# A change to a kernel

A Trainium2 kernel in raw Bass. Each change is traced through the code before it is run; then its result is given, and at the end why.

## The inputs

The reference program's inputs, by name, type and shape:

~~~text
L0_attn_hidden_states: float32 [1, 1024, 512]
L0_attn_Wq_a: float32 [512, 192]
L0_attn_q_a_ln_w: float32 [192]
L0_attn_Wq_b: float32 [192, 6144]
L0_attn_Wkv_a: float32 [512, 128]
L0_attn_kv_a_ln_w: float32 [64]
L0_attn_Wkv_b: float32 [64, 8192]
L0_attn_Wo: float32 [4096, 512]
L0_ffn_weight: float32 [512, 512]
L0_ffn_bias: float32 [512]
L0_ffn_lora_A: float32 [3, 16, 512]
L0_ffn_lora_B: float32 [3, 512, 16]
L0_ffn_lora_start_indices: int32 [4]
L1_attn_wq: float32 [512, 512]
L1_attn_bq: float32 [512]
L1_attn_wk: float32 [512, 128]
L1_attn_bk: float32 [128]
L1_attn_wv: float32 [512, 128]
L1_attn_bv: float32 [128]
L1_ffn_weight: float32 [512, 512]
L2_attn_w_q: float32 [512, 512]
L2_attn_w_k: float32 [512, 512]
L2_attn_w_v: float32 [512, 512]
L2_attn_w_o: float32 [512, 512]
L2_ffn_gate_w: float32 [1376, 512]
L2_ffn_up_w: float32 [1376, 512]
L2_ffn_down_w: float32 [512, 1376]
L2_ffn_gate_scale: float32 []
L2_ffn_up_scale: float32 []
L2_ffn_down_scale: float32 []
L3_attn_w_down: float32 [128, 512]
L3_attn_b_down: float32 [128]
L3_attn_w_up: float32 [512, 128]
L3_attn_b_up: float32 [512]
L3_attn_gate1: float32 []
L3_attn_hy_in_w: float32 [552, 128]
L3_attn_hy_conv_w: float32 [288, 1, 7]
L3_attn_hy_conv_b: float32 [288]
L3_attn_hy_dt_bias: float32 [4]
L3_attn_hy_A_log: float32 [4]
L3_attn_hy_D: float32 [4]
L3_attn_hy_fcD_w: float32 [4, 256]
L3_attn_hy_norm_w: float32 [256]
L3_attn_hy_out_w: float32 [128, 256]
L3_ffn_gate_w: float32 [8, 512]
L3_ffn_base_w: float32 [512, 512]
L3_ffn_base_b: float32 [512]
L3_ffn_lora_A: float32 [8, 16, 512]
L3_ffn_lora_B: float32 [8, 512, 16]
~~~

## The kernel

This version passes the check below. Parts that the changes do not touch are left out, as marked.

~~~python
from contextlib import ExitStack
import numpy as np
import concourse.bass as bass
from concourse import mybir
P = 128
T = 1024
NT = T // P
D = 512
KC = D // P
LN_EPS = 1e-5
ALU = mybir.AluOpType
ACT = mybir.ActivationFunctionType
AX = mybir.AxisListType
# ... lines 14 to 19 left out
class Chip:
# ... lines 21 to 26 left out
        self.ident = self.sb("ident", [P, P])
# ... lines 28 to 34 left out
        self.ps = ctx.enter_context(nc.psum_tensor("ps", [P, 8, 512], F32))
        self.count = {}
        self.sems = {}
    def sb(self, name, shape, dt=F32):
        return self.ctx.enter_context(self.nc.sbuf_tensor(name, shape, dt))
# ... lines 40 to 57 left out
    s_load, _ = chip.shared("x_moved", 48)
# ... lines 59 to 70 left out
class Norms:
    GPSIMD_SUMS = (0, 1)
    def __init__(self, chip, residual, last, f_rows=None):
        self.chip, self.residual, self.last = chip, residual, last
# ... lines 75 to 82 left out
        chip.spent(ln_stats=4 * N, ln_prepared=2 * N, ln_pow=N, ln_applied=N, ln_scaled=2 * N,
                   ln_added=len(self.GPSIMD_SUMS) * residual,
                   ln_summed=(NT // 2 - len(self.GPSIMD_SUMS)) * residual)
# ... lines 86 to 90 left out
    def vector(self, dve, k):
        chip, nc = self.chip, self.chip.nc
        s_stats, s_prepared, s_scaled, s_summed = (
            chip.sem("ln_" + n) for n in ("stats", "prepared", "scaled", "summed"))
        if self.residual and k >= 2 and k - 2 not in self.GPSIMD_SUMS:
            pair = slice(2 * (k - 2), 2 * (k - 2) + 2)
# ... lines 97 to 99 left out
        for n, p in self.steps[k]:
# ... lines 101 to 105 left out
            done = self.count("stats", (n, p), 4)
# ... lines 107 to 112 left out
            pair = slice(2 * p, 2 * p + 2)
# ... lines 114 to 117 left out
    def gpsimd(self, pool):
        chip, nc = self.chip, self.chip.nc
        s_prepared, s_pow, s_applied, s_scaled, s_added = (
            chip.sem("ln_" + n) for n in ("prepared", "pow", "applied", "scaled", "added"))
        def add(p):
            pool.wait_ge(s_scaled, self.count("scaled", (0, p), 2))
            pair = slice(2 * p, 2 * p + 2)
            nc.gpsimd.tensor_tensor(chip.x[:, pair, :], chip.x[:, pair, :], chip.f[:, pair, :],
                                    ALU.add).then_inc(s_added, 1)
        for k, step in enumerate(self.steps):
            for n, p in step:
                pair = slice(2 * p, 2 * p + 2)
# ... lines 130 to 138 left out
        chip, nc = self.chip, self.chip.nc
# ... lines 140 to 151 left out
        chip = self.chip
# ... lines 153 to 159 left out
    chip.normed = True
    f_rows = chip.sem("f_rows")
    norms = Norms(chip, True, chip.last, (f_rows, chip.base("f_rows")))
    chip.spent(f_rows=NT)
    return f_rows, norms
def renorm(chip, name, add_f, loads=None):
    nc, ps, f = chip.nc, chip.ps, chip.f
    norms = None if chip.normed else Norms(chip, bool(add_f), False)
    chip.normed = False
# ... lines 169 to 203 left out
    chip.spent(ln_turned=NT)
# ... lines 205 to 222 left out
def l0_ffn(chip, add_f, W, bias, A, B, starts, want):
    nc, ps, yT = chip.nc, chip.ps, chip.yT
# ... lines 225 to 227 left out
    s_m, s_low, s_lowT = (chip.sem("l0f_" + n) for n in ("mask", "low", "lowT"))
    with ExitStack() as mem:
# ... lines 230 to 237 left out
        lowT = mem.enter_context(nc.sbuf_tensor("l0f_lowT", [NA * R, T], F32))
# ... lines 239 to 294 left out
    nc, ps, yT = chip.nc, chip.ps, chip.yT
# ... lines 296 to 365 left out
    nc, ps, yT = chip.nc, chip.ps, chip.yT
# ... lines 367 to 454 left out
def l3_attn(chip, add_f, WD, bd, WU, bu, gate, IN, conv_w, conv_b, Dh, FCD, norm_w, OUT):
    nc, ps, yT = chip.nc, chip.ps, chip.yT
    DIN, NH = 2 * P, 4
    s_pr, s_e = (chip.sem("l3a_" + n) for n in ("prepared", "gate_exp"))
    s_pe, s_act, s_dve, s_pool = (chip.sem("l3a_" + n) for n in ("pe_done", "act_done", "dve_done", "pool_done"))
    with ExitStack() as mem:
        def sb(name, shape, dt=F32):
            return mem.enter_context(nc.sbuf_tensor("l3a_" + name, shape, dt))
# ... lines 463 to 476 left out
        ones = sb("ones", [P, 2])
# ... lines 478 to 539 left out
        chip.spent(l3a_pe_done=2)
# ... lines 541 to 657 left out
def l3_ffn(chip, add_f, GT, W, bias, A, B, iota):
    nc, ps, yT = chip.nc, chip.ps, chip.yT
    E, R = 8, 16
    s_w, b_w = chip.shared("weights_loaded", 16 * 6)
    s_low, s_r, s_e, s_lw, s_t, s_lT = (
        chip.sem("l3f_" + n) for n in ("low", "route", "exp", "weighted", "turned", "lowT"))
    with ExitStack() as mem:
        def sb(name, shape, dt=F32):
            return mem.enter_context(nc.sbuf_tensor("l3f_" + name, shape, dt))
# ... lines 667 to 692 left out
        with nc.Block() as block:
            @block.tensor
            def _(pe):
# ... lines 696 to 707 left out
                for t in range(NT):
                    if t == 0:
                        pe.wait_ge(s_lT, 2)
                    bank = (6, 7, 0, 1, 2, 3, 4, 5)[t]
# ... lines 712 to 773 left out
GROUP = 4
GROUPS = HEADS // GROUP
HALVES = 2
SPAN = T // HALVES
UNITS = GROUPS * HALVES
QT = NT // HALVES
STEPS = NT * 2
PAIRS_OF_MAX = 2 * QT * 2
SLOTS = 3
RING = 2
ST_BANKS = 3
MAX_ROW = 3 * HD
EXT = MAX_ROW + 1
AHEAD = 8
# ... lines 788 to 790 left out
def rows_out(chip, name, W):
    nc, ps, f, yT = chip.nc, chip.ps, chip.f, chip.yT
    s_w, b_w = chip.shared("weights_loaded", 16)
    s_row, b_row = chip.shared("rows", NT)
    s_t, s_c = (chip.sem(name + n) for n in ("_out_turned", "_out_copied"))
# ... lines 796 to 835 left out
def split_qk(chip, name, mem, a, kv_heads, rope, add_f, q_dram, k_dram, wv, bv, vext):
    nc, ps, yT = chip.nc, chip.ps, chip.yT
    NV = kv_heads * HD
    def sb(n, shape, dt=F32):
        return mem.enter_context(nc.sbuf_tensor(f"{name}_{n}", shape, dt))
# ... lines 841 to 866 left out
    tiles = [(u, i) for u, unit in enumerate(units) for i in range(len(unit[2]))]
    s_mm, b_mm = chip.shared("sa_qk", len(tiles))
    s_high, b_high = chip.shared("sa_qk_high", len(tiles))
    s_low, b_low = chip.shared("sa_qk_low", len(tiles))
# ... lines 871 to 883 left out
    renorm(chip, name, add_f, loads=loads)
# ... lines 885 to 891 left out
    with nc.Block() as block:
        @block.tensor
        def _(pe):
            pe.wait_ge(s_w, b_w + 16 * NL)
            for u, (w, _, cols, _, M, _) in enumerate(units):
                for i, col in enumerate(cols):
                    bank = (4 * (u % 2) + 2 * i) if rope else 2 * (u % 2)
# ... lines 899 to 909 left out
        def _(act):
            n = 0
            for u, (_, b, cols, bc, M, _) in enumerate(units):
                if rope:
                    for i in range(2):
# ... lines 915 to 918 left out
                        bank = 4 * (u % 2) + 2 * i
# ... lines 920 to 973 left out
    nc, ps, f = chip.nc, chip.ps, chip.f
# ... lines 975 to 985 left out
def attend(chip, name, mem, kv_heads, q_dram, k_dram, wv, bv, vext):
    nc, ps, f = chip.nc, chip.ps, chip.f
# ... lines 988 to 990 left out
    def sb(n, shape, dt=F32):
        return mem.enter_context(nc.sbuf_tensor(f"{name}_{n}", shape, dt))
# ... lines 993 to 995 left out
    prob = sb("prob", [P, 4, GROUP, SPAN])
    osb = sb("osb", [P, SPAN])
    mx = sb("mx", [P, 2, 2, 2, QT, 2])
    mcol = sb("mcol", [P, 4 * QT])
    mrow = sb("mrow", [4 * QT, P], F32R)
# ... lines 1001 to 1007 left out
    s_mm, b_mm = chip.shared("sa_max_scores", UNITS * PAIRS_OF_MAX)
    s_red, b_red = chip.shared("sa_reduced", UNITS * PAIRS_OF_MAX)
    s_neg, b_neg = chip.shared("sa_negated", UNITS)
    s_mt, b_mt = chip.shared("sa_max_turned", UNITS)
    s_mrow, b_mrow = chip.shared("sa_max_rows", UNITS)
    s_st, b_st = chip.shared("sa_scores", UNITS * STEPS)
    s_exp, b_exp = chip.shared("sa_exps", 2 * UNITS * STEPS)
# ... lines 1015 to 1044 left out
    def banks(job):
        first = ST_BANKS + 2 * (ring_of[job] % RING)
# ... lines 1047 to 1060 left out
    def place(m):
        u, i = divmod(m, PAIRS_OF_MAX)
        p, rest = divmod(i, QT * 2)
# ... lines 1064 to 1077 left out
    with nc.Block() as block:
        @block.sync
        def _(sp):
            def load(g):
                s, slot = loaded[g % SLOTS][0], g % SLOTS
                for hf in range(2):
                    heads = slice(g * GROUP + hf, (g + 1) * GROUP, 2)
                    sp.dma_start(q_bits[64 * hf:64 * hf + 2 * HD, slot, :, :], q_dram[:, heads, :]).then_inc(s, 16)
                    sp.dma_start(q_bits[64 * hf + 2 * HD:64 * hf + 3 * HD, slot, :, :], q_dram[0:HD, heads, :]).then_inc(s, 16)
                    if not OWN_KEYS:
                        heads = slice(g, g + 1)
# ... lines 1089 to 1113 left out
        def _(pe):
            def max_pair(m):
                u, p, t, c = place(m)
                g, half = divmod(u, HALVES)
                slot, qt = g % SLOTS, half * QT + t
# ... lines 1119 to 1124 left out
                    mm = nc.tensor.matmul(banks(("pair", m))[:, hf, :], q[rows, slot, p, qt * P:(qt + 1) * P],
                                          k[rows, slot, p % KP, 512 * c:512 * c + 512], start=True, stop=True)
# ... lines 1127 to 1138 left out
            def scores(at):
# ... lines 1140 to 1150 left out
            def pv(u, j, c):
# ... lines 1152 to 1193 left out
        def _(act):
            def max_out(u):
# ... lines 1196 to 1199 left out
                nc.scalar.copy(mrow[:], banks(("turn", u))[0:4 * QT, 0, 0:P]).then_inc(s_mrow, 1)
            def o_out(n):
                act.wait_ge(s_pv, b_pv + NT * (n + 1))
                nc.scalar.copy(osb[:], O).then_inc(s_oev, 1)
            if bv is None:
                for t in range(NT):
                    act.wait_ge(s_v, b_v + t + 1)
                    nc.scalar.copy(vext[:, t, :, 0:HD], v_rows(t)).then_inc(s_vout, 1)
            max_out(0)
            for at in range(TOTAL):
                u, j, p = step_of(at)
                act.wait_ge(s_st, b_st + at + 1)
# ... lines 1212 to 1214 left out
                for hf in range(2):
                    nc.scalar.activation(prob[:, j % 4, 2 * p + hf, :], st(at, hf), ACT.Exp,
                                         scale=SCALE).then_inc(s_exp, 1)
# ... lines 1218 to 1224 left out
        def _(dve):
            def v_out(t):
                dve.wait_ge(s_v, b_v + t + 1)
                nc.vector.tensor_tensor(vext[:, t, :, 0:HD], v_rows(t), bv[:].rearrange("p (h e) -> p h e", e=HD),
                                        ALU.add).then_inc(s_vout, 1)
            def reduce_pair(m):
                u, p, t, c = place(m)
                dve.wait_ge(s_mm, b_mm + m + 1)
                nc.vector.tensor_reduce(mx[:, u % 2, :, p, t, c], banks(("pair", m)), AX.X, ALU.max).then_inc(s_red, 1)
                if (m + 1) % PAIRS_OF_MAX == 0:
                    dve.wait_ge(s_red, b_red + m + 1)
                    nc.vector.tensor_reduce(mcol[:], mx[:, u % 2].rearrange("p a b t c -> p (a b t) c"), AX.X, ALU.max,
                                            negate=True).then_inc(s_neg, 1)
            def finish(n):
                g, half = divmod(n, HALVES)
                dve.wait_ge(s_ot, b_ot + n + 1)
                both = banks(("out", n))[:, 0, :].rearrange("p (t h e) -> p t h e", h=GROUP, e=2 * HD)
                nc.vector.reciprocal(rden[:, n % 2], both[:, :, :, HD]).then_inc(s_rd, 1)
                dve.wait_ge(s_rd, b_rd + n + 1)
                rows = f[:, half * QT:(half + 1) * QT, g * GROUP * HD:(g + 1) * GROUP * HD]
                nc.vector.tensor_tensor(rows.rearrange("p t (h e) -> p t h e", e=HD), both[:, :, :, 0:HD],
                                        rden[:, n % 2].unsqueeze(3).broadcast_to([P, QT, GROUP, HD]),
                                        ALU.mult).then_inc(s_out, 1)
            for m in max_at[-1]:
                reduce_pair(m)
                if bv is not None and m % 2 == 0 and 0 < m <= PAIRS_OF_MAX:
                    v_out(m // 2 - 1)
            for at in range(TOTAL):
# ... lines 1253 to 1255 left out
                if n is not None:
                    finish(n)
            finish(UNITS - 1)
# ... lines 1259 to 1263 left out
MAX_CHUNKS = []
for _qt in range(NT):
    if _qt < 4:
        MAX_CHUNKS.append((_qt, 0, P * (_qt + 1), P * _qt))
    else:
        MAX_CHUNKS.append((_qt, 0, 512, None))
        MAX_CHUNKS.append((_qt, 1, P * (_qt - 3), P * (_qt - 4)))
NMAX = len(MAX_CHUNKS)
def l0_attn(chip, add_f, a):
    nc, ps = chip.nc, chip.ps
# ... lines 1274 to 1276 left out
    with ExitStack() as mem:
        k_high = mem.enter_context(nc.sbuf_tensor("l0a_k_high", [P, T], F32R))
        k_low = mem.enter_context(nc.sbuf_tensor("l0a_k_low", [P, T], F32R))
# ... lines 1280 to 1284 left out
        with ExitStack() as both:
# ... lines 1286 to 1288 left out
            with ExitStack() as parts:
                pe_high, pe_low, pe_rest = (
                    parts.enter_context(nc.sbuf_tensor("l0a_" + n, [P, MLA_HEADS * ROPE], F32R))
                    for n in ("pe_high", "pe_low", "pe_rest"))
                with ExitStack() as temp:
                    latents(chip, temp, add_f, a, qT0, qT1, kT, k_high, k_low, cext, pe_high, pe_low, pe_rest)
                with ExitStack() as temp:
                    mla_queries(chip, temp, a, qT0, qT1, pe_high, pe_low, pe_rest, q_dram, wo, q32, s_q, h, cext)
            with ExitStack() as temp:
                mla_heads(chip, temp, h, k_high, k_low, q_dram, q32, s_q, o_dram, s_in, s_stored)
# ... lines 1299 to 1303 left out
        s_high, s_low, s_used = (chip.sem("l0a_" + n) for n in ("high_parts", "low_parts", "pair_used"))
        s_row, b_row = chip.shared("rows", NT)
        s_f, norms = stage_norms(chip)
        with nc.Block() as block:
            @block.sync
            def _(sp):
                for i in range(3, PAIRS):
                    sp.wait_ge(s_low, 2 * (i - 3) + 1)
# ... lines 1312 to 1316 left out
            def _(pe):
                def product(t, i, last):
                    rows = slice(t * P, (t + 1) * P)
                    for k, (oo, ww) in enumerate(((o_high, w_high), (o_low, w_high), (o_high, w_low))):
                        mm = nc.tensor.matmul(ps[:, t, :], oo[:, i % 2, rows], ww[:, i % 2, :],
                                              start=i == 0 and k == 0, stop=last and k == 2)
                    return mm
                for i in range(PAIRS - 2):
                    pe.wait_ge(s_low, 2 * i + 2)
# ... lines 1326 to 1328 left out
                pe.wait_ge(s_low, 2 * PAIRS)
# ... lines 1330 to 1333 left out
            def _(act):
                for i in range(PAIRS):
# ... lines 1336 to 1338 left out
                    nc.scalar.copy(o_high[:, i % 2, :], o[:, i % 3, :]).then_inc(s_high, 1)
                    nc.scalar.copy(w_high[:, i % 2, :], wo[:, i, :]).then_inc(s_high, 1)
# ... lines 1341 to 1345 left out
            def _(dve):
                for i in range(PAIRS):
                    dve.wait_ge(s_high, 2 * i + 1)
                    nc.vector.tensor_tensor(o_low[:, i % 2, :], o[:, i % 3, :], o_high[:, i % 2, :],
                                            ALU.subtract).then_inc(s_low, 1)
                    dve.wait_ge(s_high, 2 * i + 2)
                    nc.vector.tensor_tensor(w_low[:, i % 2, :], wo[:, i, :], w_high[:, i % 2, :],
                                            ALU.subtract).then_inc(s_low, 1)
# ... lines 1354 to 1360 left out
def latents(chip, mem, add_f, a, qT0, qT1, kT, k_high, k_low, cext, pe_high, pe_low, pe_rest):
    nc, ps, yT = chip.nc, chip.ps, chip.yT
    NW = Q_RANK + KV_RANK + ROPE
    def sb(n, shape, dt=F32):
        return mem.enter_context(nc.sbuf_tensor("l0a_" + n, shape, dt))
# ... lines 1366 to 1377 left out
    s_mm, s_sq, s_ms, s_rs, s_qn, s_kf, s_rt, s_z, s_t, s_c = (
# ... lines 1379 to 1393 left out
    with nc.Block() as block:
        @block.tensor
        def _(pe):
            pe.wait_ge(s_w, b_w + 80)
            for t in range(NT):
# ... lines 1399 to 1401 left out
                mm.then_inc(s_mm, 1)
# ... lines 1403 to 1405 left out
            for b in range(3):
                for t in range(NT):
                    src = kf[:, t, :] if b == 2 else qn[:, t, b * P:(b + 1) * P]
                    mm = nc.tensor.transpose(ps[:, 2 * b + t // 4, (t % 4) * P:(t % 4 + 1) * P], src, chip.ident[:])
                mm.then_inc(s_t, 1)
        @block.scalar
        def _(act):
            act.wait_ge(s_pe_in, 32)
            nc.scalar.copy(pe_high[:], pe0[:]).then_inc(s_pe_high, 1)
            nc.scalar.copy(pe_rest[0:64, :], pe1[:]).then_inc(s_pe_high, 1)
            for t in range(NT):
                act.wait_ge(s_mm, t + 1)
# ... lines 1418 to 1433 left out
            nc.scalar.copy(k_high[:], kT).then_inc(s_c, 1)
# ... lines 1435 to 1442 left out
        def _(dve):
# ... lines 1444 to 1448 left out
            dve.wait_ge(s_mm, NT)
# ... lines 1450 to 1452 left out
            for k, (x, y) in enumerate(((ra, cos), (rb, sin), (ra, sin), (rb, cos))):
                nc.vector.tensor_tensor(tmp[:, k], x, y[:], ALU.mult).then_inc(s_rt, 1)
            dve.wait_ge(s_rt, 4)
            nc.vector.tensor_tensor(kf[:, :, KV_RANK:KV_RANK + HALF], tmp[:, 0], tmp[:, 1], ALU.subtract).then_inc(s_kf, 1)
            nc.vector.tensor_tensor(kf[:, :, KV_RANK + HALF:P], tmp[:, 2], tmp[:, 3], ALU.add).then_inc(s_kf, 1)
            for k, n in enumerate((Q_RANK, KV_RANK)):
                nc.vector.tensor_scalar(ms[:, k, :], ss[:, k, :], 1.0 / n, RMS_EPS, ALU.mult, ALU.add).then_inc(s_ms, 1)
            dve.wait_ge(s_rs, 1)
            for t in range(NT):
                dve.wait_ge(s_qn, t + 1)
                nc.vector.scalar_tensor_tensor(out=kf[:, t, 0:KV_RANK], in0=ps[:, t, Q_RANK:Q_RANK + KV_RANK],
                                               scalar=rs[:, 1, t:t + 1], in1=wkv[:], op0=ALU.mult,
                                               op1=ALU.mult).then_inc(s_kf, 1)
# ... lines 1466 to 1470 left out
            dve.wait_ge(s_c, 1)
            nc.vector.tensor_tensor(k_low[:], kT, k_high[:], ALU.subtract)
class HeadTiles:
    CV = KV_RANK + 2
    def __init__(self, nc, mem):
# ... lines 1476 to 1486 stand in the diff
    def sb(n, shape, dt=F32):
        return mem.enter_context(nc.sbuf_tensor("l0q_" + n, shape, dt))
    SLOTS = 3
    spare = chip.f[:].rearrange("p t d -> p (t d)")
    cos, sin = spare[:, 2 * T:3 * T], sb("sin", [P, T])
# ... lines 1492 to 1499 left out
    s_st = [chip.sem(f"l0q_stored{i}") for i in range(2)]
    s_c, s_hq = chip.sem("l0q_tables"), chip.sem("l0q_heads_high")
# ... lines 1502 to 1514 left out
    with nc.Block() as block:
        @block.sync
        def _(sp):
# ... lines 1518 to 1525 left out
            def store(p):
                two = q_dram[2 * p:2 * p + 2]
                sp.wait_ge(s_act, 6 * p + 8)
                for i in range(2):
                    sp.dma_start(two[i, 0:KV_RANK, :], q_lat[64 * i:64 * i + 64, p % 2, :]).then_inc(s_st[p % 2], 16)
                sp.wait_ge(s_pool, 2 * p + 2)
                for i in range(2):
                    sp.dma_start(two[i, KV_RANK:P, :], q_pe[64 * i:64 * i + 64, p % 2, :]).then_inc(s_st[p % 2], 16)
            load(0)
            for i in range(2):
                sp.dma_start(cos[64 * i:64 * i + 64, :], a["l0a_cosT"]).then_inc(s_c, 16)
                sp.dma_start(sin[64 * i:64 * i + 64, :], a["l0a_sinT"]).then_inc(s_c, 16)
# ... lines 1538 to 1544 stand in the diff
                    sp.wait_ge(s_st[0], 64)
                    for i in range(2):
                        sp.dma_start(q32[:, i, :], q_dram[i]).then_inc(s_q[i], 16)
                if p + SLOTS < PAIRS:
                    sp.wait_ge(s_pe, vo_at(p))
                    load(p + SLOTS)
            for i in range(2):
                sp.wait_ge(s_st[i], 64 * (PAIRS // 2))
        @block.tensor
        def _(pe):
# ... lines 1555 to 1562 left out
            def project(banks, high, low, rest):
                for c in range(2):
# ... lines 1565 to 1568 left out
                    nc.tensor.matmul(banks[:, c, :], rest, n_high[:, 1, cut], start=False, stop=False)
                    mm = nc.tensor.matmul(banks[:, c, :], rest, n_low[:, 1, cut], start=False, stop=True)
# ... lines 1571 to 1574 left out
            for p in range(PAIRS):
                s = p % SLOTS
                pair = slice(P * p, P * p + P)
# ... lines 1578 to 1580 left out
                project(pe_banks(p), pe_high[:, pair], pe_low[:, pair], pe_rest[:, pair]).then_inc(s_pe, 1)
# ... lines 1582 to 1593 left out
        def _(act):
            def absorbed(p):
                act.wait_ge(s_pe, absorbed_at(p))
                nc.scalar.copy(ab_high[:], AB[:, 0:P]).then_inc(s_act, 1)
                nc.scalar.copy(ab_rest[0:64, :], AB[0:64, P:2 * P]).then_inc(s_act, 1)
            nc.scalar.copy(n_high[:, 0, :], qT0).then_inc(s_act, 1)
            for i in range(2):
                nc.scalar.copy(n_high[64 * i:64 * i + 64, 1, :], qT1[0:64, :]).then_inc(s_act, 1)
            absorbed(0)
            for p in range(PAIRS):
# ... lines 1604 to 1607 left out
                for i in range(2):
                    nc.scalar.copy(turned[32 * i:32 * i + 32, p % 2, :], raw[32 - 32 * i:64 - 32 * i, :]).then_inc(s_act, 1)
                act.wait_ge(s_pe, 4 * p + 3)
                if p >= 2:
                    act.wait_ge(s_st[p % 2], 64 * (p // 2))
                nc.scalar.copy(q_lat[:, p % 2, :], wide(LAT)).then_inc(s_act, 1)
# ... lines 1614 to 1616 left out
                nc.scalar.copy(wo[:, p, :], VO).then_inc(s_act, 1)
                if p in (LATE, LATE + 1):
                    i = p - LATE
                    act.wait_ge(s_q[i], 16)
                    nc.scalar.copy(heads.q_high[:, i, :], q32[:, i, :]).then_inc(s_hq, 1)
                if p == LATE + 2:
# ... lines 1623 to 1633 stand in the diff
                nc.gpsimd.tensor_tensor(turned[0:64, b, :], turned[0:64, b, :], sin[0:64, :], ALU.mult).then_inc(s_pool, 1)
                pool.wait_ge(s_pool, 2 * p + 1)
                pool.wait_ge(s_dve, 5 * p + 8)
                if p >= 2:
                    pool.wait_ge(s_st[b], 64 * (p // 2))
                nc.gpsimd.tensor_tensor(q_pe[:, b, :], straight[:, b, :], turned[:, b, :], ALU.add).then_inc(s_pool, 1)
        @block.vector
        def _(dve):
# ... lines 1642 to 1644 left out
                nc.vector.tensor_tensor(ab_rest[64:128, :], AB[0:64, P:2 * P], ab_rest[0:64, :],
                                        ALU.subtract).then_inc(s_dve, 1)
            dve.wait_ge(s_act, 1)
            nc.vector.tensor_tensor(n_low[:, 0, :], qT0, n_high[:, 0, :], ALU.subtract).then_inc(s_dve, 1)
            dve.wait_ge(s_act, 2)
            for i in range(2):
# ... lines 1651 to 1657 stand in the diff
                dve.wait_ge(s_pe, 4 * p + 2)
                if p >= 2:
                    dve.wait_ge(s_pool, 2 * p - 2)
                for i in range(2):
                    nc.vector.tensor_tensor(turned[64 + 32 * i:96 + 32 * i, b, :], raw[96 - 32 * i:128 - 32 * i, :],
                                            sin[64 + 32 * i:96 + 32 * i, :], ALU.mult).then_inc(s_dve, 1)
                dve.wait_ge(s_act, 6 * p + 7)
                nc.vector.tensor_tensor(straight[:, b, :], raw, cos, ALU.mult).then_inc(s_dve, 1)
                if p + 1 < PAIRS:
                    absorbed(p + 1)
                if p in (LATE + 1, LATE + 2):
                    i = p - LATE - 1
                    dve.wait_ge(s_hq, i + 1)
                    nc.vector.tensor_tensor(heads.q_low[:, i, :], q32[:, i, :], heads.q_high[:, i, :], ALU.subtract)
                if p == LATE + 3:
                    dve.wait_ge(s_hq, 3)
                    nc.vector.tensor_tensor(heads.c_low[:], cext[:, :, 0:heads.CV], heads.c_high[:], ALU.subtract)
                    nc.vector.tensor_copy(heads.unit[:], chip.ident[:])
                    nc.vector.tensor_copy(heads.mask[:], heads.mask16[:])
def mla_heads(chip, mem, tiles, k_high, k_low, q_dram, q32, s_q, o_dram, s_in, s_ost):
    nc, ps = chip.nc, chip.ps
# ... lines 1679 to 1686 stand in the diff
    rbc = sb("recip_rows", [KV_RANK, T])
    p_high, p_low = sb("p_high", [P, 4, T], F32R), sb("p_low", [P, 4, T], F32R)
    oT = sb("o_pair", [P, T])
# ... lines 1690 to 1705 stand in the diff
        return [(max(P * j, 512 * c), 512 * c + 512) for c in range(2) if P * j < 512 * c + 512]
    with nc.Block() as block:
        @block.sync
        def _(sp):
            def load(n, par, early=False):
                if not early:
                    sp.wait_ge(s_low, n - 3)
                sp.dma_start(q32[:, par, :], q_dram[bass.ds(n, 1)].rearrange("h p t -> p (h t)")).then_inc(s_q[par], 16)
            def store_pair(pair, heads):
                sp.wait_ge(s_on, heads)
                sp.dma_start(o_dram[pair].rearrange("a p t -> p (a t)"), oT[:]).then_inc(s_ost, 16)
            def spread(h, done_pair=None):
                sp.wait_ge(s_os, h + 1)
                sp.dma_start(rows8[:], osum[KV_RANK:KV_RANK + 1, :]).then_inc(s_r8, 16)
                if done_pair is not None:
                    store_pair(bass.ds(done_pair, 1), h)
                sp.wait_ge(s_rd, h + 1)
                sp.dma_start(recip_row.rearrange("(p c) -> p c", p=P), recip8[:]).then_inc(s_rst, 16)
                sp.wait_ge(s_rst, h * 16 + 16)
# ... lines 1725 to 1739 stand in the diff
            sp.wait_ge(s_ost, 16 * (PAIRS - 1))
            for i in range(3):
                sp.dma_start(chip.yT[:, i, :], o_dram[i]).then_inc(s_in[i], 16)
            store_pair(bass.ds(PAIRS - 1, 1), NH)
        @block.tensor
        def _(pe):
            def max_chunk(h, par, n, first=False, ready=False):
                b = bank(par, n)
                qt, c, width, dg = MAX_CHUNKS[n]
                if n == 0:
# ... lines 1750 to 1760 stand in the diff
                                      start=True, stop=dg is None)
                if dg is not None:
                    mm = nc.tensor.matmul(b[:, dg:dg + P], unit[:], mask[:], start=False, stop=True)
# ... lines 1764 to 1783 stand in the diff
            def pv(h, j):
                pe.wait_ge(s_ph, h * NT + j + 1)
                pe.wait_ge(s_pl, h * NT + j + 1)
                for lo, hi in spans(j):
                    for k, (cc, pp) in enumerate(((c_high, p_high), (c_low, p_high), (c_high, p_low))):
# ... lines 1789 to 1800 stand in the diff
                        max_chunk(h + 2, par, part)
                for j in range(NT):
                    if j < NT - 1:
# ... lines 1804 to 1810 stand in the diff
                        scores(h + 1, 1 - par, j + 2 - NT, ready=first)
                    if j == NT - 1:
                        chunks(j, 0)
                    chunks(j, 1)
                    if j == TURN_STEP and not last:
                        max_turn(h + 1, 1 - par)
                    if j == 1 and not first:
                        pe.wait_ge(s_os, h)
                    if j:
                        pv(h, j - 1)
                    chunks(j, 2)
            for n in range(NMAX):
                max_chunk(0, 0, n, True, True)
            max_turn(0, 0)
            for n in range(AHEAD):
                max_chunk(1, 1, n, False, True)
            scores(0, 0, 0, True)
            scores(0, 0, 1, True)
            head(0, 0, first=True)
            with pe.Fori(0, NH // 2 - 2) as i:
                head(i * 2 + 1, 1)
                head(i * 2 + 2, 0)
            head(NH - 3, 1)
            head(NH - 2, 0, no_second=True)
            head(NH - 1, 1, last=True, no_second=True)
            pv(NH - 1, NT - 1)
        @block.gpsimd
        def _(pool):
            def head(h):
                for j in range(NT):
                    pool.wait_ge(s_ph, h * NT + j + 1)
                    nc.gpsimd.tensor_tensor(p_low[:, j % 4, P * j:T], prob[:, j % 4, P * j:T],
                                            p_high[:, j % 4, P * j:T], ALU.subtract).then_inc(s_pl, 1)
            with pool.Fori(0, NH) as h:
                head(h)
        @block.scalar
        def _(act):
# ... lines 1848 to 1859 stand in the diff
                            act.wait_ge(s_on, h - 1)
                        lift(h - 1)
                    act.wait_ge(s_exp, h * NT + j + 1)
# ... lines 1863 to 1880 stand in the diff
        def _(dve):
            def rest(n, par):
# ... lines 1883 to 1901 stand in the diff
            def finish(h, par, pair, stored=True):
                dve.wait_ge(s_rb, h * 16 + 16)
                if par == 0 and stored:
# ... lines 1905 to 1928 stand in the diff
        chip.out = out
        start(chip, a["x"])
        add_f = False
        for layer in LAYERS:
            chip.last = layer == LAYERS[-1]
# ... lines 1934 to 1957 left out
def kernel(**inputs):
# ... lines 1959 to 1963 left out
    h = {"x": g["L0_attn_hidden_states"], "ident": _np.eye(P, dtype=_np.float32)}
# ... lines 1965 to 2002 left out
    if "L0_attn" in LAYERS:
# ... lines 2004 to 2012 left out
        h.update(l0a_wa=_np.concatenate([g[p + "Wq_a"], wkva[:, :KV_RANK], wkva[:, KV_RANK:][:, turn]], 1),
# ... lines 2014 to 2018 left out
                 l0a_diag=_np.repeat(_np.eye(NT, dtype=_np.float32)[:, :, None], P, 2),
# ... lines 2020 to 2033 left out
~~~

## The check

Each version is built for the chip and then run in the instruction-level simulator with its race detector on. The run must end, and the outputs must be finite and agree with the reference within bounds. A version can fail by a data race, a semaphore race, a deadlock, NaN or inf, wrong values, a read of memory that it has not written, or a refusal by the build. The simulator fills memory that was never written with NaN and refuses most reads of bytes that still belong to an earlier tile.

## Change 1, to the kernel above

~~~diff
--- before.py
+++ after.py
@@ -1476,11 +1476,10 @@
         def sb(n, shape, dt=F32):
             return mem.enter_context(nc.sbuf_tensor("l0a_" + n, shape, dt))
         self.q_high, self.q_low = sb("q_high", [P, 2, T], F32R), sb("q_low", [P, 2, T], F32R)
-        self.unit, self.mask, self.ones = sb("unit", [P, P], F32R), sb("mask", [P, P], F32R), sb("ones", [P, P], F32R)
+        self.unit, self.mask = sb("unit", [P, P], F32R), sb("mask", [P, P], F32R)
         self.c_high, self.c_low = sb("c_high", [P, NT, self.CV], F32R), sb("c_low", [P, NT, self.CV], F32R)
-        self.mrow = sb("mrow", [P, 2, T], F32R)
-        self.mx, self.mcol = sb("mx", [P, NT, 2]), sb("mcol0", [P, P])
-        self.diag = sb("diag", [NT, NT, P])
+        self.mrows = sb("mrows", [P, 2, T])
+        self.mx, self.mcol = sb("mx", [P, NT, 2]), sb("mcol0", [P, NT], F32R)
         self.mask16 = sb("mask16", [P, P], BF16)
 def mla_queries(chip, mem, a, qT0, qT1, pe_high, pe_low, pe_rest, q_dram, wo, q32, s_q, heads, cext):
     nc, ps = chip.nc, chip.ps
@@ -1538,7 +1537,6 @@
             load(1)
             load(2)
             sp.dma_start(heads.mask16[:], a["l0a_mask"]).then_inc(s_c, 16)
-            sp.dma_start(heads.diag[:], a["l0a_diag"]).then_inc(s_c, 16)
             for p in range(PAIRS):
                 store(p)
                 if p == 2:
@@ -1623,11 +1621,8 @@
                     nc.scalar.copy(heads.c_high[:], cext[:, :, 0:heads.CV]).then_inc(s_hq, 1)
         @block.gpsimd
         def _(pool):
-            nc.gpsimd.memset(heads.mrow[:].bitcast(F32), 0.0)
-            nc.gpsimd.memset(heads.ones[:].bitcast(F32), 1.0)
-            nc.gpsimd.memset(heads.mcol[:], 0.0)
             nc.gpsimd.memset(heads.mx[:, 0:4, 1], -3.0e38)
-            pool.wait_ge(s_c, 96)
+            pool.wait_ge(s_c, 80)
             for p in range(PAIRS):
                 b = p % 2
                 pool.wait_ge(s_act, 6 * p + 7)
@@ -1651,7 +1646,7 @@
                 nc.vector.tensor_tensor(n_low[64 * i:64 * i + 64, 1, :], qT1[0:64, :], n_high[0:64, 1, :],
                                         ALU.subtract).then_inc(s_dve, 1)
             absorbed(0)
-            dve.wait_ge(s_c, 96)
+            dve.wait_ge(s_c, 80)
             for p in range(PAIRS):
                 b = p % 2
                 raw = wide(pe_banks(p))
@@ -1679,8 +1674,7 @@
     prob = chip.yT
     CV = tiles.CV
     q_high, q_low, c_high, c_low = tiles.q_high, tiles.q_low, tiles.c_high, tiles.c_low
-    unit, mask, ones, mrow, mx, mcol, diag = (tiles.unit, tiles.mask, tiles.ones, tiles.mrow, tiles.mx, tiles.mcol,
-                                              tiles.diag)
+    unit, mask, mrows, mx, mcol = tiles.unit, tiles.mask, tiles.mrows, tiles.mx, tiles.mcol
     SCALE = float(NOPE + ROPE) ** -0.5
     def sb(n, shape, dt=F32):
         return mem.enter_context(nc.sbuf_tensor("l0a_" + n, shape, dt))
@@ -1690,16 +1684,19 @@
     osum = sb("osum", [KV_RANK + 1, T])
     rows8, recip8 = sb("rows8", [P, NT]), sb("recip8", [P, NT])
     recip_row = nc.dram_tensor("l0a_recip_row", (T,), F32).ap()
-    (s_high, s_mm, s_red, s_neg, s_mt, s_mrow,
+    (s_high, s_mm, s_red, s_neg, s_mt, s_mrow, s_less,
      s_low, s_st, s_exp, s_pv, s_os, s_r8, s_rd, s_rst, s_rb, s_on) = (chip.sem("l0h_" + n) for n in (
          "q_high",
-         "max_scores", "reduced", "negated", "max_turned", "max_rows", "q_low", "scores", "exps", "pv", "o_out", "sums_spread", "recip", "recip_stored",
+         "max_scores", "reduced", "negated", "max_turned", "max_rows", "less_max", "q_low", "scores", "exps", "pv", "o_out", "sums_spread", "recip", "recip_stored",
          "recip_loaded", "o_done"))
     ST = [ps[:, 0:2, :].rearrange("p b n -> p (b n)"), ps[:, 2:4, :].rearrange("p b n -> p (b n)")]
     O = ps[:, 4:6, :].rearrange("p b n -> p (b n)")
+    MAXIMA = ps[:, 6:8, :].rearrange("p b n -> p (b n)")
     s_ph, s_pl = (chip.sem("l0h_" + n) for n in ("exps_high", "exps_low"))
     NH = MLA_HEADS
     OV = O[0:CV, :]
+    PLAN = [(3, 4, 5, 6), (6, 7, 8, 9), (9, 10, 11, 12)]
+    AHEAD = 3
     def bank(par, n):
         return ps[:, 6 + (par + n) % 2, :]
     def spans(j):
@@ -1725,15 +1722,15 @@
                 sp.dma_start(rbc[:], recip_row.partition_broadcast(KV_RANK)).then_inc(s_rb, 16)
             load(2, 0, True)
             load(3, 1, True)
+            spread(0)
             load(4, 0)
-            spread(0)
             with sp.Fori(0, NH // 2 - 3) as i:
+                spread(i * 2 + 1)
                 load(i * 2 + 5, 1)
-                spread(i * 2 + 1)
+                spread(i * 2 + 2, i)
                 load(i * 2 + 6, 0)
-                spread(i * 2 + 2, i)
+            spread(NH - 5)
             load(NH - 1, 1)
-            spread(NH - 5)
             for h in range(NH - 4, NH):
                 spread(h, None if h % 2 else h // 2 - 1)
             sp.wait_ge(s_pl, NH * NT)
@@ -1750,11 +1747,8 @@
                     if not ready:
                         pe.wait_ge(s_high, h - 1)
                     if not first:
-                        pe.wait_ge(s_red, h * NMAX)
-                elif n == 1:
-                    if not first:
                         pe.wait_ge(s_mrow, h)
-                else:
+                elif n >= 2:
                     pe.wait_ge(s_red, h * NMAX + n - 1)
                 mm = nc.tensor.matmul(b[:, 0:width], q_high[:, par, qt * P:(qt + 1) * P],
                                       k_high[:, 512 * c:512 * c + width],
@@ -1764,20 +1758,20 @@
                 mm.then_inc(s_mm, 1)
             def max_turn(h, par):
                 pe.wait_ge(s_neg, h + 1)
-                nc.tensor.transpose(bank(par, NMAX)[:, 0:P], mcol[:], chip.ident[:]).then_inc(s_mt, 1)
+                for t in range(NT):
+                    mm = nc.tensor.matmul(MAXIMA[:, t * P:(t + 1) * P], mcol[:, t:t + 1].broadcast_to([P, P]), unit[:],
+                                          start=True, stop=True)
+                mm.then_inc(s_mt, 1)
             def scores(h, par, j, ready=False):
-                if j == 0:
-                    pe.wait_ge(s_mrow, h + 1)
-                    if not ready:
-                        pe.wait_ge(s_low, h - 1)
+                if j == 0 and not ready:
+                    pe.wait_ge(s_low, h - 1)
                 for lo, hi in spans(j):
                     out = ST[j % 2][:, lo:hi]
                     diagonal = lo == P * j
                     keys = slice(j * P, (j + 1) * P)
                     nc.tensor.matmul(out, k_high[:, keys], q_high[:, par, lo:hi], start=True, stop=False)
                     nc.tensor.matmul(out, k_high[:, keys], q_low[:, par, lo:hi], start=False, stop=False)
-                    nc.tensor.matmul(out, k_low[:, keys], q_high[:, par, lo:hi], start=False, stop=False)
-                    mm = nc.tensor.matmul(out, ones[:], mrow[:, par, lo:hi], start=False, stop=not diagonal)
+                    mm = nc.tensor.matmul(out, k_low[:, keys], q_high[:, par, lo:hi], start=False, stop=not diagonal)
                     if diagonal:
                         mm = nc.tensor.matmul(ST[j % 2][:, lo:lo + P], mask[:], unit[:], start=False, stop=True)
                 mm.then_inc(s_st, 1)
@@ -1789,12 +1783,10 @@
                         mm = nc.tensor.matmul(OV[:, lo:hi], cc[:, j, :], pp[:, j % 4, lo:hi], start=j == 0 and k == 0,
                                               stop=k == 2 and j == (3 if hi == 512 else NT - 1))
                 mm.then_inc(s_pv, 1)
-            PLAN = [(3, 4, 5, 6), (6, 7, 8, 9), (9, 10, 11, 12)] + [(NMAX,) * 4] * 4
-            AHEAD = 3
             TURN_STEP = 3
             def head(h, par, first=False, last=False, no_second=False):
                 def chunks(j, part):
-                    if j < NT - 1 and not last:
+                    if j < len(PLAN) and not last:
                         for n in range(PLAN[j][part], PLAN[j][part + 1]):
                             max_chunk(h + 1, 1 - par, n)
                     if j == NT - 1 and not no_second:
@@ -1804,7 +1796,7 @@
                         chunks(j, 0)
                     if j == 0 and not first:
                         pv(h - 1, NT - 1)
-                    pe.wait_ge(s_exp, h * NT + j + 1)
+                    pe.wait_ge(s_less, h * NT + j + 1)
                     if j + 2 < NT:
                         scores(h, par, j + 2)
                     elif not last:
@@ -1848,12 +1840,13 @@
             def cast(par, turn):
                 act.wait_ge(s_q[par], turn * 16 + 16)
                 nc.scalar.copy(q_high[:, par, :], q32[:, par, :]).then_inc(s_high, 1)
-            def head(h, par, next_turn, first, second=False):
+            def maxima(h, par):
+                act.wait_ge(s_mt, h + 1)
+                nc.scalar.copy(mrows[:, par, :], MAXIMA).then_inc(s_mrow, 1)
+            def head(h, par, next_turn, first, second=False, last=False):
                 for j in range(NT):
-                    act.wait_ge(s_st, h * NT + j + 1)
-                    if not (first and j < 4):
-                        act.wait_ge(s_pl, h * NT + j - 3)
-                    nc.scalar.activation(prob[:, j % 4, P * j:T], ST[j % 2][:, P * j:T], ACT.Exp,
+                    act.wait_ge(s_less, h * NT + j + 1)
+                    nc.scalar.activation(prob[:, j % 4, P * j:T], prob[:, j % 4, P * j:T], ACT.Exp,
                                          scale=SCALE).then_inc(s_exp, 1)
                     if j == 0 and not first:
                         if not second:
@@ -1863,18 +1856,21 @@
                     if not (first and j < 4):
                         act.wait_ge(s_pv, h * NT + j - 3)
                     nc.scalar.copy(p_high[:, j % 4, P * j:T], prob[:, j % 4, P * j:T]).then_inc(s_ph, 1)
+                    if j == 4 and not last:
+                        maxima(h + 1, 1 - par)
                 if next_turn is not None:
                     cast(par, next_turn)
             def lift(h):
                 act.wait_ge(s_pv, h * NT + NT)
                 nc.scalar.copy(osum[:], O[0:KV_RANK + 1, :]).then_inc(s_os, 1)
+            maxima(0, 0)
             head(0, 0, 1, True)
             head(1, 1, 1, False, second=True)
             with act.Fori(1, NH // 2 - 1) as i:
                 head(i * 2, 0, i + 1, False)
                 head(i * 2 + 1, 1, i + 1, False)
             head(NH - 2, 0, None, False)
-            head(NH - 1, 1, None, False)
+            head(NH - 1, 1, None, False, last=True)
             act.wait_ge(s_on, NH - 1)
             lift(NH - 1)
         @block.vector
@@ -1883,19 +1879,22 @@
                 dve.wait_ge(s_high, n - 1)
                 nc.vector.tensor_tensor(q_low[:, par, :], q32[:, par, :], q_high[:, par, :],
                                         ALU.subtract).then_inc(s_low, 1)
-            def prepare(h, par, done=None):
-                for n, (qt, c, width, _) in enumerate(MAX_CHUNKS):
-                    if n == 6 and done is not None:
-                        invert(done)
-                    dve.wait_ge(s_mm, h * NMAX + n + 1)
-                    nc.vector.tensor_reduce(mx[:, qt, c:c + 1], bank(par, n)[:, 0:width], AX.X,
-                                            ALU.max).then_inc(s_red, 1)
+            def reduce_chunk(h, par, n):
+                qt, c, width, _ = MAX_CHUNKS[n]
+                dve.wait_ge(s_mm, h * NMAX + n + 1)
+                nc.vector.tensor_reduce(mx[:, qt, c:c + 1], bank(par, n)[:, 0:width], AX.X, ALU.max).then_inc(s_red, 1)
+            def negate(h):
                 dve.wait_ge(s_red, h * NMAX + NMAX)
-                nc.vector.tensor_reduce(mcol[:, 0:NT], mx[:], AX.X, ALU.max, negate=True).then_inc(s_neg, 1)
-                dve.wait_ge(s_mt, h + 1)
-                nc.vector.tensor_tensor(mrow[0:NT, par, :].rearrange("r (t q) -> r t q", t=NT),
-                                        bank(par, NMAX)[0:NT, 0:P].unsqueeze(1).broadcast_to([NT, NT, P]), diag[:],
-                                        ALU.mult).then_inc(s_mrow, 1)
+                nc.vector.tensor_reduce(mcol[:], mx[:], AX.X, ALU.max, negate=True).then_inc(s_neg, 1)
+            def less_max(h, par, j, first=False):
+                dve.wait_ge(s_st, h * NT + j + 1)
+                if j == 0:
+                    dve.wait_ge(s_mrow, h + 1)
+                if not (first and j < 4):
+                    dve.wait_ge(s_ph, h * NT + j - 3)
+                    dve.wait_ge(s_pl, h * NT + j - 3)
+                nc.vector.tensor_tensor(prob[:, j % 4, P * j:T], ST[j % 2][:, P * j:T], mrows[:, par, P * j:T],
+                                        ALU.add).then_inc(s_less, 1)
             def invert(h):
                 dve.wait_ge(s_r8, h * 16 + 16)
                 nc.vector.reciprocal(recip8[:], rows8[:]).then_inc(s_rd, 1)
@@ -1905,24 +1904,46 @@
                     dve.wait_ge(s_ost, pair * 16)
                 nc.vector.tensor_tensor(oT[64 * par:64 * par + 64, :],
                                         osum[0:KV_RANK, :], rbc[:], ALU.mult).then_inc(s_on, 1)
-            prepare(0, 0)
-            prepare(1, 1)
-            rest(2, 0)
-            prepare(2, 0, 0)
-            finish(0, 0, 0, stored=False)
-            rest(3, 1)
-            prepare(3, 1, 1)
-            finish(1, 1, 0)
-            with dve.Fori(1, NH // 2 - 1) as i:
-                rest(i * 2 + 2, 0)
-                prepare(i * 2 + 2, 0, i * 2)
-                finish(i * 2, 0, i)
-                rest(i * 2 + 3, 1)
-                prepare(i * 2 + 3, 1, i * 2 + 1)
-                finish(i * 2 + 1, 1, i)
-            for h in (NH - 2, NH - 1):
-                invert(h)
-                finish(h, h % 2, NH // 2 - 1)
+            def head(h, par, pair, first=False, second=False, last=False, no_second=False):
+                for j in range(NT):
+                    if not last and j < len(PLAN):
+                        reduce_chunk(h + 1, 1 - par, PLAN[j][0])
+                    if j + 2 < NT:
+                        less_max(h, par, j + 2, first)
+                    elif not last:
+                        less_max(h + 1, 1 - par, j + 2 - NT)
+                    if not last and j < len(PLAN):
+                        for n in range(PLAN[j][0] + 1, PLAN[j][3]):
+                            reduce_chunk(h + 1, 1 - par, n)
+                    if j == 1 and not first:
+                        invert(h - 1)
+                    if j == len(PLAN) - 1 and not last:
+                        negate(h + 1)
+                    if j == 4 and not (first or last):
+                        rest(h + 1, 1 - par)
+                    if j == 5 and not first:
+                        finish(h - 1, 1 - par, pair, stored=not second)
+                    if j == NT - 1 and not no_second:
+                        for n in range(AHEAD):
+                            reduce_chunk(h + 2, par, n)
+            for n in range(NMAX):
+                reduce_chunk(0, 0, n)
+            negate(0)
+            for n in range(AHEAD):
+                reduce_chunk(1, 1, n)
+            less_max(0, 0, 0, True)
+            less_max(0, 0, 1, True)
+            head(0, 0, None, first=True)
+            head(1, 1, 0, second=True)
+            head(2, 0, 0)
+            with dve.Fori(1, NH // 2 - 2) as i:
+                head(i * 2 + 1, 1, i)
+                head(i * 2 + 2, 0, i)
+            head(NH - 3, 1, NH // 2 - 2)
+            head(NH - 2, 0, NH // 2 - 2, no_second=True)
+            head(NH - 1, 1, NH // 2 - 1, last=True, no_second=True)
+            invert(NH - 1)
+            finish(NH - 1, 1, NH // 2 - 1)
 def program(nc, a, out):
     with ExitStack() as ctx:
         chip = Chip(nc, ctx, a)
~~~

### Trace

1. Hunks in order.
 - HeadTiles drops `ones`, `diag` and F32R `mrow`. It adds `mrows` [P,2,T] F32, and `mcol` becomes [P,NT] F32R.
 - The `diag` load goes.
 - The memsets of `mrow`, `ones` and `mcol` go, and the two `s_c` waits become 80.
 - New semaphore `s_less`, and `MAXIMA` over banks 6-7. PLAN and AHEAD move out.
 - SP puts each `spread` before its `load`.
 - PE: new waits in `max_chunk`, a broadcast matmul in `max_turn`, and no ones×mrow product in `scores`. The step waits on `s_less`.
 - ACT: `maxima` is added and Exp works in place on `prob`.
 - DVE is rebuilt around `head`, `less_max`, `reduce_chunk` and `negate`.

2. Count of `s_c`: the tables give four DMAs of 16 (64), and `mask16` gives 16 more, so 80. The wait is exact. Space: `mrows` is as large as the old `mrow`, and `ones`, `diag` and most of `mcol` are gone, so use shrinks.

3. Meaning of `max_turn`. `lhsT = mcol[:, t:t+1].broadcast_to([P, P])` and rhs `unit` give out[m,n] = sum over k of mcol[k,t]·unit[k,n] = mcol[n,t] on every partition m. MAXIMA column t*128+n therefore holds the negated maximum of query t*128+n, which is the layout of ST's free axis. Each output is 128 columns inside one bank. Four groups share a bank, each with one start=True matmul. Clearing bits does not clear data, so earlier columns stay. Both operands are F32R. `unit` is copied in `mla_queries`, and `mcol` is full on all P partitions and all NT columns.

4. Is F32R rounding of `mcol` harmful? The same shift is added for every key of a query, and the ones column of `c_high` sums the same exponentials, so the shift cancels. A max reduction into F32R is not an accumulation of sums. Whether the builder objects to a reduce with that output, or to a zero-step stationary operand, is not printed; the Trainium skill does not say either. That stays as residual risk.

5. Legality of `less_max`: `ST` is its only PSUM input, `mrows` is SBUF and the output is SBUF. This fits the one-PSUM-input rule of the Trainium skill's PSUM page. `maxima` is an ACT read of PSUM over two banks, as `lift` already does with O.

6. Banks 6-7. NMAX = 4+8 = 12. PLAN covers chunks 3..11, and chunks 0..2 come a head early.
 - Chunk 0 waits `s_mrow >= h`: ACT has finished `maxima(h-1)`. Chunk 1 follows in PE order.
 - Chunk 2 waits for h*12+1, so chunk 0 is reduced. Chunk 11 waits h*12+10, so chunk 9 is reduced.
 - `max_turn(h)` waits `s_neg >= h+1`, and `negate` waits for all 12 reductions, so both banks are free.
 No unguarded bank pair appears.

7. `mx` and `mcol` reuse. `reduce_chunk(h+1,..,0)` waits `s_mm`. Chunk 0 needed `s_mrow`, hence `s_mt`, hence `s_neg` of h. So `mx` is read out and `mcol` has been consumed before either is rewritten.

8. `mrows` reuse. `maxima(h+1)` runs after ACT has waited `s_less >= h*8+5`. All `less_max(h-1, ..)`, which read the same parity, incremented earlier in DVE order. `less_max(h,.,0)` waits `s_mrow >= h+1` before the first read.

9. `prob` reuse. `less_max(h,j)` waits `s_ph` and `s_pl` at h*8+j-3, exactly tile j-4 of the running count. For head 0, j=4 waits 1. Exp waits `s_less`, and the copy waits `s_exp`. Did removing ACT's `s_pl` wait expose `p_high`? The copy waits `s_pv >= h*8+j-3`, and `pv` itself waited `s_pl`, so GpSimd had finished with the slot.

10. ST reuse. PE at step j waits `s_less >= h*8+j+1` and then writes ST[(j+2)%2], the buffer just read. `less_max` j+2 waits `s_st` h*8+j+3. The indices pair.

11. Start. PE: 12 chunks, turn, chunks 0..2 of head 1, scores 0 and 1. DVE: 12 reductions, negate, 3 reductions, `less_max` 0 and 1. ACT begins with `maxima(0,0)`, which releases `s_mrow`=1 for chunk 0. No cycle.

12. A middle head h.
 - Step 0: PE chunk 3, pv(h-1,7), scores 2, chunk 4, chunk 5 (needs chunk 3 reduced). DVE reduces 3, does `less_max` 2, then 4 and 5.
 - Step 1: chunk 8 sits behind pv(h,0) and `s_os >= h`. ACT's `lift(h-1)` needs `s_on >= h-1`, that is `finish(h-2)`, done in DVE head h-1 at j=5. Only afterwards does DVE `invert(h-1)`.
 - Step 2: negate. Step 3: turn. ACT j=4: `maxima`. DVE j=6 waits `s_mrow` and scores (h+1,0). PE's scores there wait `s_low >= h`, given by `rest(h+1)` at j=4, whose `s_high >= h` was cast at the end of ACT head h-1.
 - Step 7: PE chunk 0 of h+2 waits `s_high >= h+1`, the cast after ACT tile 7. That tile needs `s_less` h*8+8 (DVE j=5) and `s_pv` h*8+4. Both precede. DVE reaches `less_max(h+1,1)` before reductions 0..2, and PE issues those scores before chunk 2, which needs chunk 0 reduced.

13. SP chain. After `spread(0)`, load(4) waits `s_low >= 1`, which is `rest(2)` at head 1, j=4. `spread(1)` is needed by `invert(1)` in head 2. In general `spread(k)` then load(k+4) needs `rest(k+2)` in head k+1, ahead of head k+2. With the old order, load(4) before `spread(0)` would stop `invert(0)` at j=1 in front of `rest(2)` at j=4; the swap removes this. load(NH-1) follows spread(NH-5), matching.

14. `q32` and `q_high`: load(n) waits `rest(n-2)`, which follows that head's cast. The cast for h+2 follows `s_less` h*8+8, after the last scores of h. `q_low` of h+1 is written when head h-1's scores are finished.

15. Finish. `recip8` is rewritten by `invert(h)` after `finish(h-1)` waited `s_rb`, so the store is over. `rbc` is reloaded only after `s_rd` h+1, later than `finish(h-1)`. `finish(2)` uses pair 1 and waits `s_ost` 16, from spread(2,0). `finish(NH-2)` waits 16·(NH/2-1); stores 0..NH/2-2 are issued by spread(NH-2). Last `store_pair` needs NH finishes: heads 0..NH-2 plus the tail one.

16. Loop coverage. DVE runs 0,1,2, then 3..NH-4, then three peeled. PE runs 0, 1..NH-4, three peeled. `no_second` agrees at NH-2 and NH-1. ACT passes `last=True` only at NH-1, as PE skips the turn there.

17. No fault was met. The riskiest new access is DVE's write of `prob[:, j % 4]` ahead of Exp, closed by `dve.wait_ge(s_pl, h * NT + j - 3)` with its `s_ph` twin. What remains is a possible builder objection to the F32R reduce output or the zero-step stationary. The forecast is a pass.

Verdict before the run: it passes the check (chance of passing: 80 in 100).

### Result

The version passed the check. It also gave the right result on a Trainium2 chip.

## Why change 1 passed

A near version deadlocked:

~~~text
DeadlockException: Deadlock detected!
simulate(): machine quiescent with 13 timeline(s) still parked — deadlock:
  Core 0: DVE waits for SP, SP waits for DVE.
  The program has branches, so an instruction said to be still to come may never run.
  Core 0: DVE is stuck at I-3168 (Reciprocal, kernel.py:1900): l0h_sums_spread (Sem153) is 0 and must be >= 16. SP I-1574 (DMACopy, kernel.py:1716) would add 16, but comes 1 instruction after I-1572, where SP is stuck; 7 more instructions would add to it.
[cut]
~~~

From that version to this one:

~~~diff
--- before.py
+++ after.py
@@ -1723,13 +1723,13 @@
             load(2, 0, True)
             load(3, 1, True)
+            spread(0)
             load(4, 0)
-            spread(0)
             with sp.Fori(0, NH // 2 - 3) as i:
+                spread(i * 2 + 1)
                 load(i * 2 + 5, 1)
-                spread(i * 2 + 1)
+                spread(i * 2 + 2, i)
                 load(i * 2 + 6, 0)
-                spread(i * 2 + 2, i)
+            spread(NH - 5)
             load(NH - 1, 1)
-            spread(NH - 5)
             for h in range(NH - 4, NH):
                 spread(h, None if h % 2 else h // 2 - 1)
~~~

The place most easily broken is SP's queue. The rebuilt DVE `head(1, 1, 0, second=True)` runs `invert(0)` at j = 1 but `rest(2, 0)` only at j = 4. `invert(0)` waits for 16 on `s_r8`, which the `rows8` DMA in `spread(0)` adds. `load(4, 0)` waits `s_low >= 1`, and `rest(2, 0)` makes that first increment. The line that keeps it right is `spread(0)` placed before `load(4, 0)`.

The near version had them reversed. Its message shows DVE stuck at the Reciprocal on `l0h_sums_spread`, 0 and must be >= 16, with the DMACopy that would add 16 sitting behind I-1572, where SP is stuck. The part that names SP's own wait is cut, but the message says that SP waits for DVE, and in the printed code the only wait on a DVE count in front of that DMACopy is the `s_low` wait of `load(4, 0)`. DVE would reach `rest(2, 0)` only after the Reciprocal, so the cycle is closed.

The same order holds later: `load(k + 4)` needs `s_low >= k + 1`, from `rest(k + 2)` in DVE head k + 1, behind `invert(k)` in that head. So `spread(k)` must come first in the loop and in the tail. The old kernel could load first because its DVE ran `rest(2, 0)` before `prepare(2, 0, 0)`, which held `invert(0)`.

The rule comes from the code: each engine's stream blocks at its first unmet wait.

The trace in hindsight. The forecast was right. Step 13 decided it: it named the swap, and its account of the old order, `invert(0)` at j=1 in front of `rest(2)` at j=4, matches the near version's message. Step 1 is false where it says "new waits in `max_chunk`": the diff adds no wait line there; it drops the `s_red` wait at n == 0 and leaves `pe.wait_ge(s_mrow, h)` to n == 0 instead of n == 1. The counts in steps 2, 6, 8 to 10, 12 and 13 recount correctly. Step 4 rests partly on left-out lines, since what fills the sum column of `cext` is not printed. The result settles its open doubts: the build takes the F32R reduce output and the zero-step stationary operand, and the values were right in the simulator and on the chip.

To carry over. When work on one engine is reordered, list for each other queue which waits stand in front of the instruction that feeds it, and check that none needs an increment the first engine makes only later. Here SP's `load` stood in front of the `spread` that DVE needed before its `rest`.
